# A change to a kernel

A Trainium2 kernel in raw Bass. Each change is traced through the code before it is run; then its result is given, and at the end why.

## The inputs

From the reference program:

~~~python
kernel_name = 'mk_adaln_d1_jaxref_r8_0dc757'
~~~

The reference program's inputs, by name, type and shape:

~~~text
L0_attn_x: float32 [8, 512, 256]
L0_attn_w_in: float32 [1280, 256]
L0_attn_w_out: float32 [256, 256]
L0_ffn_w_gate_up: float32 [2048, 256]
L0_ffn_w_proj: float32 [256, 1024]
L0_c: float32 [8, 256]
L0_wmod: float32 [256, 1536]
~~~

## The kernel

This version passes the check below. Parts that the changes do not touch are left out, as marked.

~~~python
import numpy as np
import concourse.bass as bass
from concourse import mybir
from contextlib import ExitStack
def adaln_attention_ffn_kernel(nc, x, w_in, w_out, w_gate_up, w_proj, c, wmod, gate_rows, out):
    fp32, fp16, bf16, i32 = mybir.dt.float32, mybir.dt.float16, mybir.dt.bfloat16, mybir.dt.int32
    ALU, ACT, AX = mybir.AluOpType, mybir.ActivationFunctionType, mybir.AxisListType
    P = 128
    B, S, D = x.shape
    HID = w_gate_up.shape[0] // 2
    NT = S // P
    NC = D // P
    NM = w_in.shape[0] // P
    NH = HID // P
    HEADS, CHUNK, GROUP = 16, 64, 64
    HD = D // HEADS
# ... lines 17 to 26 left out
    Q, K, V, A, G = range(5)
    ORDER = [2 * kind + h for kind in (A, K, V, G, Q) for h in range(NC)]
    SA, CA, GA, SB, CB, GB = range(6)
    ctx = ExitStack()
    with ctx:
        def sb(name, shape, dt=fp32):
            return ctx.enter_context(nc.sbuf_tensor(name, shape, dt))
        def sem(name):
            return ctx.enter_context(nc.semaphore(name))
        x_all = sb("x_all", [P, B, NT, D])
        ident = sb("ident", [P, P])
        ident16 = sb("ident16", [P, P], bf16)
        ones = sb("ones", [P, P])
# ... lines 40 to 42 left out
        win_hi = sb("win_hi", [P, NC, NM * P], fp16)
        win_lo = sb("win_lo", [P, NC, NM * P], fp16)
        woutT = sb("woutT", [P, NC, D])
        wguT = sb("wguT", [P, NC, 2 * HID], bf16)
        wprojT = sb("wprojT", [P, NH, D], bf16)
# ... lines 48 to 50 left out
        cols_f = sb("cols_f", [P, B, 2 * NC + 3])
        one_col = sb("one_col", [P, 3])
# ... lines 53 to 55 left out
        WU, WP = 2 * HID // P * D, D // P * HID
        WUNIT = 2 * S
        wraw = sb("wraw", [P, WU + WP])
# ... lines 59 to 75 left out
        w_peak = sb("w_peak", [P, 1])
        w_peak1 = sb("w_peak1", [1, 1])
# ... lines 78 to 84 left out
        xn2 = ffn_in[:, 0].rearrange("p (t d) -> p t d", d=D)
        h1 = sb("h1", [P, NC, S])
        h1_hi = sb("h1_hi", [P, NC, S], fp16)
        h1_lo = sb("h1_lo", [P, NC, S], fp16)
        h2 = ffn_in[:, 1].rearrange("p (c s) -> p c s", s=S)
        h2_hi = ffn_in[:, 2, 0:S].bitcast(fp16).rearrange("p (c s) -> p c s", s=S)
        h2_lo = ffn_in[:, 2, S:2 * S].bitcast(fp16).rearrange("p (c s) -> p c s", s=S)
        now_h1 = sb("now_h1", [P, 2 * NC])
        now_p = sb("now_p", [P, NM])
        now_f = sb("now_f", [P, 2 * NC + 3])
        decay = sb("decay", [P, NC, S])
        kv = sb("kv", [P, NC, S])
        v_t = sb("v_t", [P, NC, S])
        query = sb("query", [P, 2, NC * S])
        q_t = query[:, 0].rearrange("p (c s) -> p c s", s=S)
        q_sq = query[:, 1].rearrange("p (c s) -> p c s", s=S)
        gate = sb("gate", [P, NC, S])
# ... lines 102 to 104 left out
        memory = recur[:, 1].rearrange("p (c s) -> p c s", s=S)
        gv = recur[:, 2].rearrange("p (c s) -> p c s", s=S)
        QH = P // HD
# ... lines 108 to 116 left out
        ffn_g = sb("ffn_g", [P, NT, D])
        hidden_all = sb("hidden_all", [P, 2, 6 * S])
        hid_hl = hidden_all[:, :, :].rearrange("p a b -> p (a b)")[:, 0:8 * S].bitcast(fp16).rearrange(
            "p (m t k c) -> p m t k c", m=NH, t=NT, k=2)
        pick = sb("pick", [P, 2, P])
        late = wraw[:, :].rearrange("p (n s) -> p n s", s=S)
# ... lines 123 to 137 stand in the diff
                return wguT[:, k, 4 * n * P:4 * (n + 1) * P]
            first = 4 * (n - 4) + 2 * k
            return wprojT[:, first:first + 2, :].rearrange("p t d -> p (t d)")
        wmod_sb = ffn_in[:, :, :].rearrange("p a b -> p (a b)").rearrange("p (n m) -> p n m", m=6 * D)
# ... lines 142 to 146 left out
        ring = [ctx.enter_context(nc.psum_tensor(f"ring{n}", [P, S], fp32)) for n in range(4)]
        turn = [ctx.enter_context(nc.psum_tensor(f"turn{n}", [P, S], fp32)) for n in range(NC)]
        rows = [ctx.enter_context(nc.psum_tensor(f"rows{n}", [P, S], fp32)) for n in range(2)]
# ... lines 150 to 153 left out
        stored = sem("stored")
        blocks_ok = sem("blocks_ok")
        ident_ok, consts_ok, sel_ok = sem("ident_ok"), sem("consts_ok"), sem("sel_ok")
        c_silu, cT_ps, cT_ok, mod_ps, mod_ok = sem("c_silu"), sem("cT_ps"), sem("cT_ok"), sem("mod_ps"), sem("mod_ok")
        gc_ok = sem("gc_ok")
        gates_stored, gates_in = sem("gates_stored"), [sem("ga_in"), sem("gb_in")]
        peak_ok, peaks_ps, cols_ok = sem("peak_ok"), sem("peaks_ps"), sem("cols_ok")
        row_scales, win_scaled = sem("row_scales"), [sem("win_scaled_v"), sem("win_scaled_s")]
        win_ps, winhi_ok, winlo_ok = sem("win_ps"), sem("winhi_ok"), sem("winlo_ok")
        wout_ps, woutT_ok = sem("wout_ps"), sem("woutT_ok")
        v_setup = sem("v_setup")
        gc_steps = sem("gc_steps")
# ... lines 166 to 172 stand in the diff
        t1_ps, t2_ps = sem("t1_ps"), sem("t2_ps")
        h1_act, h1_ok, h2_act, h2_ok = sem("h1_act"), sem("h1_ok"), sem("h2_act"), sem("h2_ok")
        proj_ps, proj_read = sem("proj_ps"), sem("proj_read")
        nowp_ok, nowh_ok, nowf_ok = sem("nowp_ok"), sem("nowh_ok"), sem("nowf_ok")
        kv_ok, gated_ok = sem("kv_ok"), sem("gated_ok")
        v_at = sem("v_at")
        qsum_ps, qms_ok, seed_ok, newton, qrs_ok, qrs_ps, q_scaled = (
            sem("qsum_ps"), sem("qms_ok"), sem("seed_ok"), sem("newton"), sem("qrs_ok"), sem("qrs_ps"), sem("q_scaled"))
        qwide_ok = sem("qwide_ok")
        y_ok, wo_ps, x1_ok, wga_ok = sem("y_ok"), sem("wo_ps"), sem("x1_ok"), sem("wga_ok")
        gate_ps, up_ps, silu_ok, hid_ok = sem("gate_ps"), sem("up_ps"), sem("silu_ok"), sem("hid_ok")
        hi_ok, lo_ok = sem("hi_ok"), sem("lo_ok")
        h2_last = sem("h2_last")
        gram_ps, hms_ok, hrs_ok = sem("gram_ps"), sem("hms_ok"), sem("hrs_ok")
        down_ps, f_scaled, out_ok, last_out = sem("down_ps"), sem("f_scaled"), sem("out_ok"), sem("last_out")
# ... lines 188 to 200 stand in the diff
            def load_wmod(n):
                sp.dma_start(wmod_sb[:, :, n * S:(n + 1) * S],
                             wmod[:, n * S:(n + 1) * S].rearrange("(n p) m -> p n m", p=P)).then_inc(wmod_in[n], 16)
            sp.dma_start(c_sb[:, :], c).then_inc(c_in, 16)
            sp.dma_start(win[:, :, :], w_in.rearrange("(n p) m -> p n m", p=P)).then_inc(win_in, 16)
# ... lines 206 to 217 left out
            for n in range(2):
                sp.wait_ge(gc_ok, n + 1)
                sp.dma_start(gate_rows[n], gclamp[:, n]).then_inc(gates_stored, 16)
                sp.wait_ge(gates_stored, 16 * (n + 1))
                sp.dma_start(gates[:, n, :, :].rearrange("p b d -> p (b d)"),
                             gate_rows[n].rearrange("b d -> (b d)").partition_broadcast(P)).then_inc(gates_in[n], 16)
            x_rows = out.rearrange("b (n p) m -> b p n m", p=P)
            with sp.Fori(0, B - 1) as b:
# ... lines 226 to 235 stand in the diff
            return x_all[:, bass.ds(b, 1)].rearrange("p b n m -> p (b n) m")
        def row_of(table, b):
            if isinstance(b, int):
                return table[:, b]
            return table[:, bass.ds(b, 1)].rearrange("p b n -> p (b n)")
        def gate_of(b, which):
            if isinstance(b, int):
                return gates[:, which, b:b + 1]
            return gates[:, which, bass.ds(b, 1)]
# ... lines 245 to 333 left out
        def _(act):
# ... lines 335 to 345 left out
            def win_high(j):
                kind = WIN_ORDER[j]
                act.wait_ge(win_ps, j + 1)
                act.activation(win_hi[:, :, 2 * kind * P:2 * (kind + 1) * P].rearrange("p c (m k) -> p m c k", k=P),
                               win_bank[j][:, :].rearrange("p (m c k) -> p m c k", c=NC, k=P),
                               ACT.Copy).then_inc(winhi_ok, 1)
# ... lines 352 to 361 stand in the diff
                    ins = act.activation(wscale[u][:, k * S:(k + 1) * S], banks[k][:, :], ACT.Copy)
                ins.then_inc(wscale_ok, 1)
# ... lines 364 to 370 stand in the diff
                               scale=now[:, h:h + 1]).then_inc(done, 1)
                act.activation(hh_hi[:, h], turn[h][:, :], ACT.Identity, bias=now[:, NC + h:NC + h + 1],
                               scale=now[:, h:h + 1]).then_inc(done, 1)
            def take(now, table, b, done):
                act.activation(now[:, :], row_of(table, b), ACT.Copy).then_inc(done, 1)
            def modulate1(b):
                if not isinstance(b, int) or b > 0:
                    take(now_h1, cols_h1, b, nowh_ok)
                    act.wait_ge(nowh_ok, b)
# ... lines 380 to 409 stand in the diff
                        modulate_half(n - T2_AT + 1, h2, h2_hi, now_f, h2_act)
            def query_ms(b):
                act.wait_ge(qsum_ps, b + 1)
                act.activation(q_nms[:, :], rows[0][:, 0:QN], ACT.Identity, bias=one_col[:, 2:3], scale=-0.5 / HD)
                act.activation(q_ms[:, :], rows[0][:, 0:QN], ACT.Identity, bias=one_col[:, 1:2],
                               scale=1.0 / HD).then_inc(qms_ok, 1)
            def query_widen(b):
                act.wait_ge(qrs_ok, b + 1)
                act.activation(q_rs_wide[:, :].rearrange("p (q e) -> p q e", e=HD),
                               q_rs[:, :].unsqueeze(2).to_broadcast([P, QN, HD]), ACT.Copy).then_inc(qwide_ok, 1)
            def silu(f, m):
                act.wait_ge(gate_ps, f * NH + m + 1)
                act.activation(silu_g[:, m % 2], ring[2 * ((m + 1) % 2)][:, :], ACT.Silu,
                               scale=now_f[:, 2 * NC:2 * NC + 1]).then_inc(silu_ok, 1)
            def high(f, m):
# ... lines 425 to 433 stand in the diff
                        query_ms(b)
                    if m == WIDEN_AT and b is not None:
                        query_widen(b)
                high(f, NH - 1)
                if following is not None:
                    modulate1(following)
                if not isinstance(f, int) or f < B - 1:
                    act.wait_ge(hid_ok, (f + 1) * NH)
                    act.wait_ge(hms_ok, f + 1)
                    take(now_f, cols_f, f + 1, nowf_ok)
            mod_rows(0)
            for j in range(5):
                win_high(j)
# ... lines 447 to 493 stand in the diff
            projections(B - 1, B - 2)
            ffn(B - 2, B - 1)
            act.wait_ge(nowf_ok, B)
            act.wait_ge(t2_ps, B)
# ... lines 498 to 500 left out
        def _(dve):
# ... lines 502 to 563 left out
            def normalise(k, b, dst, tiles=range(NT), after=0, signal=False):
                dve.wait_ge(ln_rstd[k], b + 1 + after)
                for t in tiles:
                    ins = dve.tensor_scalar(dst[:, t], x_of(b)[:, t], meanvar[:, k, t, 0:1], rstd[:, k, t:t + 1],
                                            ALU.subtract, ALU.mult)
                if signal or tiles[-1] == NT - 1:
                    ins.then_inc(ln_xn[k], 1)
            def low_parts(n, hh, hh_hi, hh_lo, act_done, done, halves=range(NC)):
                for h in halves:
                    dve.wait_ge(act_done, (n * NC + h + 1) * 2)
                    dve.tensor_tensor(hh_lo[:, h], hh[:, h], hh_hi[:, h], ALU.subtract).then_inc(done, 1)
            def recurrence_prefix(b):
                for h in range(NC):
                    dve.wait_ge(proj_read, b * NM + h + 1)
                    dve.tensor_scalar(decay[:, h], decay[:, h], 0.5, 0.5, ALU.mult, ALU.add).then_inc(v_at, 1)
                    dve.wait_ge(v_at, b * V_AT + 4 * h + 1)
                    dve.tensor_scalar(decay[:, h], decay[:, h], 0.6, 0.9995, ALU.max, ALU.min).then_inc(v_at, 1)
                    dve.wait_ge(v_at, b * V_AT + 4 * h + 2)
                    dve.tensor_scalar(restart[:, h, 0:S:CHUNK], decay[:, h, 0:S:CHUNK], 1.0 / GUARD, None,
# ... lines 583 to 589 stand in the diff
                for h in range(NC):
                    dve.wait_ge(kv_ok, b * NC + h + 1)
# ... lines 592 to 600 stand in the diff
                                  ALU.bitwise_xor).then_inc(seed_ok, 1)
            def gate_half(b, h):
                if h == 0:
                    dve.wait_ge(proj_read, b * NM + 8)
                    dve.wait_ge(v_at, b * V_AT + 6 * NC)
# ... lines 606 to 637 left out
            def hidden(f, m):
                dve.wait_ge(silu_ok, f * NH + m + 1)
                dve.wait_ge(up_ps, f * NH + m + 1)
                dve.scalar_tensor_tensor(hid[:, m], ring[2 * ((m + 1) % 2) + 1][:, :],
                                         now_f[:, 2 * NC + 1:2 * NC + 2], silu_g[:, m % 2],
                                         ALU.mult, ALU.mult).then_inc(hid_ok, 1)
            def low(f, m):
# ... lines 645 to 652 stand in the diff
                    ins = dve.tensor_tensor_reduce(
                        out=gram, in0=gram,
# ... lines 655 to 669 stand in the diff
            first_ln(0)
            dve.wait_ge(mod_ok, 1)
# ... lines 672 to 684 left out
            def win_low(j):
# ... lines 686 to 688 left out
                dve.tensor_tensor(win_lo[:, :, at].rearrange("p c (m k) -> p m c k", k=P),
                                  win_bank[j][:, :].rearrange("p (m c k) -> p m c k", c=NC, k=P),
                                  win_hi[:, :, at].rearrange("p c (m k) -> p m c k", k=P),
                                  ALU.subtract).then_inc(winlo_ok, 1)
            for j in range(3):
                win_low(j)
            low_parts(0, h1, h1_hi, h1_lo, h1_act, h1_ok)
# ... lines 696 to 702 stand in the diff
                link(dve.tensor_tensor(mag, mag, scl, ALU.mult))
                link(dve.scalar_tensor_tensor(mag.bitcast(i32), w.bitcast(i32), SIGNS, mag.bitcast(i32),
                                              ALU.bitwise_and, ALU.bitwise_or))
                dve.tensor_tensor(mag, mag, w, ALU.subtract).then_inc(tern_ok, 1)
            def ffn_tiles(f, b=None, following=None, first=False):
                for m in range(NH):
# ... lines 709 to 711 left out
                    if 1 <= m <= NC and b is not None:
                        gate_half(b, m - 1)
                    if m == GW_AT and b is not None:
# ... lines 715 to 720 stand in the diff
                        normalise(0, following, xn1, range(XN_TILES))
                low(f, NH - 1)
                if following is not None:
                    normalise(0, following, xn1, range(XN_TILES, NT))
# ... lines 725 to 765 left out
            for h in range(NC):
                gate_half(0, h)
# ... lines 768 to 773 stand in the diff
            modulation_powers(1)
# ... lines 775 to 799 stand in the diff
            query_scale(1)
            combine(1)
            hidden_squares(0)
            low_parts(2, h1, h1_hi, h1_lo, h1_act, h1_ok)
# ... lines 804 to 809 left out
            for n in range(2):
                tiles = range(2 * n, 2 * n + 2)
                first_residual(f, (n,))
                dve.wait_ge(x1_ok, 2 * f + n + 1)
# ... lines 814 to 822 stand in the diff
                dve.tensor_scalar(dst[:, 1], turn[1][:, :], now_f[:, 1:2], now_f[:, NC + 1:NC + 2],
                                  ALU.mult, ALU.add).then_inc(h2_last, 1)
            low_parts(f, h2, h2_hi, h2_lo, h2_act, h2_ok, range(1))
            dve.wait_ge(h2_last, 2)
            dve.tensor_tensor(h2_lo[:, 1], h2[:, 1], h2_hi[:, 1], ALU.subtract).then_inc(h2_ok, 1)
# ... lines 828 to 838 stand in the diff
            pe.wait_ge(c_silu, 1)
            for h in range(NC):
                mm = pe.transpose(turn[0][:, h * B:(h + 1) * B], c_act[:, h * P:(h + 1) * P], ident[0:B, 0:B])
            mm.then_inc(cT_ps, 1)
# ... lines 843 to 865 left out
            def turn_tokens(src, done, tiles=range(NT)):
                for h in range(NC):
                    for t in tiles:
                        mm = pe.transpose(turn[h][:, t * P:(t + 1) * P], src[:, t, h * P:(h + 1) * P], ident[:, :])
                if tiles[-1] == NT - 1:
                    mm.then_inc(done, 1)
            def ln_turn1(b):
                pe.wait_ge(ln_xn[0], b + 1)
                turn_tokens(xn1, t1_ps)
# ... lines 875 to 903 stand in the diff
                    for h in range(NC):
                        at = (j * NC + h) * QH
                        mm = pe.matmul(rows[0][:, at:at + QH], q_sq[:, h, j * P:(j + 1) * P], head_sum[:, :],
                                       start=True, stop=True)
                mm.then_inc(qsum_ps, 1)
# ... lines 909 to 926 left out
            def gate_up(f, m, b=None):
                if m < 2 and b is not None:
                    pe.wait_ge(proj_read, b * NM + 8 + 2 * m)
                if m >= 2:
                    pe.wait_ge(silu_ok, f * NH + m - 1)
                    pe.wait_ge(hid_ok, f * NH + m - 1)
                for which, done in ((0, gate_ps), (1, up_ps)):
                    k, at = 0, (which * NH + m) * P
                    for h in range(NC):
                        if m == 0 and which == 0:
                            pe.wait_ge(h2_ok, f * NC + h + 1)
                        for r in (h2_hi, h2_lo):
                            mm = pe.matmul(ring[2 * ((m + 1) % 2) + which][:, :], wguT[:, h, at:at + P], r[:, h, :],
                                           start=(k == 0), stop=(k == 3))
                            k += 1
                    mm.then_inc(done, 1)
            def square_sums(n):
                for t in (2 * n, 2 * n + 1):
                    for m in range(NH):
                        mm = pe.matmul(ring[n][:, (t % 2) * 2 * P:(t % 2 + 1) * 2 * P], hid_hl[:, m, t, 0],
# ... lines 947 to 966 stand in the diff
                for k in range(2):
                    for j in range(4):
                        if n < 4:
                            at = n * WUNIT + j * D + k * P
                        else:
                            at = WU + (j % 2) * HID + (4 * (n - 4) + 2 * k + j // 2) * P
                        mm = pe.transpose(banks[k][:, j * P:(j + 1) * P], wraw[:, at:at + P], ident[:, :])
                mm.then_inc(wraw_ps, 1)
            def mean_unit(u, banks):
                pe.wait_ge(wmag_ok, u + 1)
                for k in range(2):
                    mm = pe.matmul(banks[k][:, :], block_mean[:, :], wmag[u][:, k * S:(k + 1) * S], start=True, stop=True)
                mm.then_inc(wmean_ps, 1)
# ... lines 980 to 988 stand in the diff
                for u in range(4):
                    for j in range(8):
                        at = (u * 8 + j) * 2
                        mm = pe.matmul(turn[0][:, at:at + 2], wscale[u][:, j * P:(j + 1) * P], ident16[:, 0:P:GROUP],
                                       start=True, stop=True)
                mm.then_inc(scales_ps, 1)
# ... lines 995 to 1008 left out
            pe.wait_ge(mod_ok, 1)
            turn_win(4)
            ln_turn1(0)
# ... lines 1012 to 1062 stand in the diff
                for m in range(NC):
                    mm = pe.transpose(ring[0][:, h * D + m * P:h * D + (m + 1) * P], wout[:, m, h * P:(h + 1) * P],
                                      ident[:, :])
            mm.then_inc(wout_ps, 1)
# ... lines 1067 to 1094 stand in the diff
                project(b, b - 1)
                for m in range(NH):
                    gate_up(b - 1, m, b)
                    if m == QSUM_AT:
# ... lines 1099 to 1103 left out
            attend_and_expand(B - 1)
            query_spread(B - 1)
            down(B - 2, (0, 1))
# ... lines 1107 to 1124 stand in the diff
    import numpy as _np
    import concourse.bacc as _bacc
    from concourse import mybir as _mybir
# ... lines 1128 to 1141 left out
~~~

## The check

Each version is built for the chip and then run in the instruction-level simulator with its race detector on. The run must end, and the outputs must be finite and agree with the reference within bounds. A version can fail by a data race, a semaphore race, a deadlock, NaN or inf, wrong values, a read of memory that it has not written, or a refusal by the build. The simulator fills memory that was never written with NaN and refuses most reads of bytes that still belong to an earlier tile.

## Change 1, to the kernel above

~~~diff
--- before.py
+++ after.py
@@ -123,15 +123,16 @@
         hid = late[:, 0:NH]
         silu_g = late[:, NH:NH + 2]
         hid_ms, hid_rs = late[:, NH + 3, 0:NT], late[:, NH + 3, NT:2 * NT]
-        w_bf = hidden_all[:, 0].bitcast(bf16)
         UNITS = (0, 2, 1, 3, 4, 5)
-        def unit_spaces(u):
+        def unit_raw(u, k):
             n = UNITS[u]
-            if n < 4:
-                return [wraw[:, n * WUNIT + k * S:n * WUNIT + (k + 1) * S].bitcast(bf16) for k in range(2)]
-            return [wraw[:, WU + k * HID + (n - 4) * S:WU + k * HID + (n - 3) * S].bitcast(bf16) for k in range(2)]
-        wide = [unit_spaces(u) for u in range(6)]
-        wmag, wscale = [part[0] for part in wide], [part[1] for part in wide]
+            at = n * WUNIT + k * S if n < 4 else WU + k * HID + (n - 4) * S
+            return wraw[:, at:at + S].bitcast(bf16)
+        def unit_space(at):
+            return hidden_all[:, at // (6 * S), at % (6 * S):at % (6 * S) + S].bitcast(bf16)
+        w_bf = [unit_space(at * S) for at in (0, 1, 2, 3, 8, 9)]
+        wmag = [unit_raw(u, 0) for u in range(4)] + [unit_space(at * S) for at in (10, 11)]
+        wscale = [unit_raw(u, 1) for u in range(6)]
         def unit_target(u, k):
             n = UNITS[u]
             if n < 4:
@@ -166,7 +167,7 @@
         wraw_ps, wbf_ok, wmag_ok = sem("wraw_ps"), sem("wbf_ok"), sem("wmag_ok")
         wmean_ps, wscale_ok = sem("wmean_ps"), sem("wscale_ok")
         tern_ok, wsum_ps, wT_ok = sem("tern_ok"), sem("wsum_ps"), sem("wT_ok")
-        scales_ps = sem("scales_ps")
+        scales_ps, nowf_first = sem("scales_ps"), sem("nowf_first")
         wpk_ok, wpk_ps = sem("wpk_ok"), sem("wpk_ps")
         ln_own, ln_agg, ln_stats, ln_rstd, ln_xn = (
             [sem(f"{name}{k + 1}") for k in range(2)] for name in ("ln_own", "ln_agg", "ln_stats", "ln_rstd", "ln_xn"))
@@ -188,13 +189,17 @@
         WIN_ORDER = (A, K, V, G, Q)
         win_bank = ring[0:4] + rows[0:1]
         mod_bank = (rows[0], rows[1], rows[1])
+        last_bank = rows[0:2] + ring[2:4]
         STEPS = 4
+        LAST_TILES = ((0, 2), (2, 1), (3, 1))
         T2_AT = 6
         QSUM_AT = 0
         XN_AT, XN_TILES = 5, 2
         WIDEN_AT = 6
         GW_AT = 4
         LN_AT = 2
+        TERN_AT, SUM_AT = (1, 3), (3, 5)
+        TARGET_BANKS = (turn, turn, rows, rows, rows, rows)
         block = ctx.enter_context(nc.Block())
         @block.sync
         def _(sp):
@@ -226,10 +231,11 @@
                 sp.wait_ge(out_ok, b + 1)
                 sp.dma_start(x_rows[bass.ds(b, 1)].rearrange("b p n m -> p (b n) m"),
                              x_all[:, bass.ds(b, 1)].rearrange("p b n m -> p (b n) m")).then_inc(stored, 16)
-            for n in range(2):
+            for n, (first, count) in enumerate(LAST_TILES):
+                at = slice(first, first + count)
                 sp.wait_ge(last_out, n + 1)
-                sp.dma_start(x_rows[B - 1][:, 2 * n:2 * n + 2], x_all[:, B - 1, 2 * n:2 * n + 2]).then_inc(stored, 16)
-            sp.wait_ge(stored, 16 * (B + 1))
+                sp.dma_start(x_rows[B - 1][:, at], x_all[:, B - 1, at]).then_inc(stored, 16)
+            sp.wait_ge(stored, 16 * (B - 1 + len(LAST_TILES)))
         def x_of(b):
             if isinstance(b, int):
                 return x_all[:, b]
@@ -352,10 +358,9 @@
             def round_unit(u, banks):
                 act.wait_ge(wraw_ps, u + 1)
                 for k in range(2):
-                    act.activation(w_bf[:, u * WUNIT + k * S:u * WUNIT + (k + 1) * S], banks[k][:, :],
-                                   ACT.Copy).then_inc(wbf_ok, 1)
+                    act.activation(w_bf[u][:, k * S:(k + 1) * S], banks[k][:, :], ACT.Copy).then_inc(wbf_ok, 1)
                 act.wait_ge(wbf_ok, 2 * u + 2)
-                act.activation(wmag[u], w_bf[:, u * WUNIT:(u + 1) * WUNIT], ACT.Abs, scale=2.0).then_inc(wmag_ok, 1)
+                act.activation(wmag[u], w_bf[u], ACT.Abs, scale=2.0).then_inc(wmag_ok, 1)
             def scale_unit(u, banks):
                 act.wait_ge(wmean_ps, u + 1)
                 for k in range(2):
@@ -364,7 +369,7 @@
             def store_unit(u):
                 act.wait_ge(wsum_ps, u + 1)
                 for k in range(2):
-                    ins = act.activation(unit_target(u, k), rows[k][:, :], ACT.Copy)
+                    ins = act.activation(unit_target(u, k), TARGET_BANKS[u][k][:, :], ACT.Copy)
                 ins.then_inc(wT_ok, 1)
             def modulate_half(h, hh, hh_hi, now, done):
                 act.activation(hh[:, h], turn[h][:, :], ACT.Identity, bias=now[:, NC + h:NC + h + 1],
@@ -380,30 +385,31 @@
                 act.wait_ge(t1_ps, b + 1)
                 for h in range(NC):
                     modulate_half(h, h1, h1_hi, now_h1, h1_act)
-            def projections(b, f=None, between=None):
-                if isinstance(b, int) and b == 0:
-                    act.wait_ge(cols_ok, 2)
+            def evacuate(b, n):
+                m = ORDER[n]
+                kind, h = m // NC, m % NC
+                act.wait_ge(proj_ps, b * NM + n + 1)
+                src, scale = ring[n % 4][:, :], now_p[:, m:m + 1]
+                if kind == A:
+                    ins = act.activation(decay[:, h], src, ACT.Tanh, bias=one_col[:, 0:1], scale=scale)
+                elif kind == K:
+                    ins = act.activation(kv[:, h], src, ACT.Tanh, scale=scale)
+                elif kind == V:
+                    ins = act.activation(v_t[:, h], src, ACT.Copy, scale=scale)
+                elif kind == G:
+                    ins = act.activation(gate[:, h], src, ACT.Tanh, scale=scale)
+                else:
+                    act.activation(q_sq[:, h], src, ACT.Square, scale=scale)
+                    ins = act.activation(q_t[:, h], src, ACT.Copy, scale=scale)
+                ins.then_inc(proj_read, 1)
+            def take_projection_scales(b):
                 take(now_p, cols_p, b, nowp_ok)
                 act.wait_ge(nowp_ok, b + 1)
-                for n, m in enumerate(ORDER):
-                    kind, h = m // NC, m % NC
-                    act.wait_ge(proj_ps, b * NM + n + 1)
-                    src, scale = ring[n % 4][:, :], now_p[:, m:m + 1]
-                    if kind == A:
-                        ins = act.activation(decay[:, h], src, ACT.Tanh, bias=one_col[:, 0:1], scale=scale)
-                    elif kind == K:
-                        ins = act.activation(kv[:, h], src, ACT.Tanh, scale=scale)
-                    elif kind == V:
-                        ins = act.activation(v_t[:, h], src, ACT.Copy, scale=scale)
-                    elif kind == G:
-                        ins = act.activation(gate[:, h], src, ACT.Tanh, scale=scale)
-                    else:
-                        act.activation(q_sq[:, h], src, ACT.Square, scale=scale)
-                        ins = act.activation(q_t[:, h], src, ACT.Copy, scale=scale)
-                    ins.then_inc(proj_read, 1)
-                    if between is not None:
-                        between(n)
-                    if f is not None and T2_AT - 1 <= n < T2_AT - 1 + NC:
+            def projections(b, f):
+                take_projection_scales(b)
+                for n in range(NM):
+                    evacuate(b, n)
+                    if T2_AT - 1 <= n < T2_AT - 1 + NC:
                         if n == T2_AT - 1:
                             act.wait_ge(nowf_ok, f + 1)
                             act.wait_ge(t2_ps, f + 1)
@@ -425,9 +431,11 @@
                 act.wait_ge(hid_ok, f * NH + m + 1)
                 act.activation(hid_hl[:, m, :, 0], hid[:, m].rearrange("p (t c) -> p t c", c=P),
                                ACT.Copy).then_inc(hi_ok, 1)
-            def ffn(f, b=None, following=None):
+            def ffn(f, b=None, following=None, first=False):
                 for m in range(NH):
                     silu(f, m)
+                    if first and m in SUM_AT:
+                        store_unit(4 + SUM_AT.index(m))
                     if m >= 1:
                         high(f, m - 1)
                     if m == QSUM_AT and b is not None:
@@ -447,47 +455,51 @@
             act.wait_ge(cols_ok, 1)
             modulate1(0)
             mod_rows(1)
-            def first_units(n):
+            act.wait_ge(cols_ok, 2)
+            take_projection_scales(0)
+            for n in range(NM):
+                evacuate(0, n)
                 if n == 3:
                     round_unit(0, rows)
                 elif n == 6:
                     round_unit(1, rows)
-            def later_units(n):
-                if n == 0:
-                    store_unit(0)
-                elif n == 1:
-                    store_unit(1)
-                elif n == 2:
-                    round_unit(4, rows)
-                elif n == 3:
-                    scale_unit(4, rows)
-                elif n == 4:
-                    round_unit(5, rows)
-                elif n == 5:
-                    scale_unit(5, rows)
-                    act.wait_ge(cols_ok, 2 + NC + 1)
-                    take(now_f, cols_f, 0, nowf_ok)
-                elif n == 7:
-                    store_unit(2)
-                elif n == 8:
-                    store_unit(3)
-            projections(0, between=first_units)
             mod_rows(2)
             query_ms(0)
             scale_unit(0, ring[2:4])
             scale_unit(1, ring[0:2])
+            modulate1(1)
             round_unit(2, ring[2:4])
             act.wait_ge(wout_ps, 1)
             act.activation(woutT[:, :, :].rearrange("p c m -> p (c m)"), ring[0][:, :], ACT.Copy, scale=0.5).then_inc(woutT_ok, 1)
             scale_unit(2, rows)
+            round_unit(3, turn)
             query_widen(0)
-            modulate1(1)
-            round_unit(3, ring[2:4])
-            scale_unit(3, ring[0:2])
-            projections(1, 0, between=later_units)
-            store_unit(4)
-            store_unit(5)
-            ffn(0, 1, 2)
+            take_projection_scales(1)
+            for n in range(8):
+                evacuate(1, n)
+            scale_unit(3, rows)
+            for n in range(8, NM):
+                evacuate(1, n)
+            store_unit(0)
+            act.wait_ge(gc_ok, 2)
+            act.wait_ge(peaks_ps, 2)
+            round_unit(4, rows)
+            store_unit(1)
+            scale_unit(4, rows)
+            act.wait_ge(cols_ok, 2 + NC)
+            take(now_f, cols_f, 0, nowf_first)
+            act.wait_ge(nowf_first, 1)
+            act.wait_ge(t2_ps, 1)
+            for h in range(NC):
+                modulate_half(h, h2, h2_hi, now_f, h2_act)
+            round_unit(5, rows)
+            scale_unit(5, rows)
+            store_unit(2)
+            store_unit(3)
+            act.wait_ge(cols_ok, 2 + NC + 1)
+            act.activation(now_f[:, 2 * NC:], cols_f[:, 0, 2 * NC:], ACT.Copy).then_inc(nowf_ok, 1)
+            act.wait_ge(nowf_ok, 1)
+            ffn(0, 1, 2, first=True)
             with act.Fori(2, B - 1) as i:
                 projections(i, i - 1)
                 ffn(i - 1, i, i + 1)
@@ -583,7 +595,7 @@
                                       ALU.mult).then_inc(v_at, 1)
                     dve.wait_ge(v_at, b * V_AT + 4 * h + 3)
                     dve.tensor_tensor_scan(prefix[:, h], decay[:, h], restart[:, h], 0.0, ALU.mult, ALU.max).then_inc(v_at, 1)
-            def recurrence(b):
+            def key_value(b):
                 for h in range(NC):
                     dve.wait_ge(proj_read, b * NM + 5 + h)
                     dve.tensor_tensor(kv[:, h], kv[:, h], v_t[:, h], ALU.mult).then_inc(kv_ok, 1)
@@ -592,9 +604,13 @@
                     if h == 0:
                         dve.wait_ge(v_at, b * V_AT + 4 * NC)
                     dve.scalar_tensor_tensor(kv[:, h], prefix[:, h], 1.0, kv[:, h], ALU.min, ALU.mult).then_inc(v_at, 1)
+            def memory_scan(b, h):
+                dve.wait_ge(v_at, b * V_AT + 4 * NC + h + 1)
+                dve.tensor_tensor_scan(memory[:, h], decay[:, h], kv[:, h], 0.0, ALU.mult, ALU.add).then_inc(v_at, 1)
+            def recurrence(b):
+                key_value(b)
                 for h in range(NC):
-                    dve.wait_ge(v_at, b * V_AT + 4 * NC + h + 1)
-                    dve.tensor_tensor_scan(memory[:, h], decay[:, h], kv[:, h], 0.0, ALU.mult, ALU.add).then_inc(v_at, 1)
+                    memory_scan(b, h)
             def query_seed(b):
                 dve.wait_ge(qms_ok, b + 1)
                 dve.tensor_scalar(seed[:, :], q_ms[:, :].bitcast(i32), 1, -1, ALU.logical_shift_right,
@@ -645,8 +661,8 @@
                 dve.wait_ge(hi_ok, f * NH + m + 1)
                 dve.tensor_tensor(hid_hl[:, m, :, 1], hid[:, m].rearrange("p (t c) -> p t c", c=P),
                                   hid_hl[:, m, :, 0], ALU.subtract).then_inc(lo_ok, 1)
-            def hidden_squares(f):
-                for t in range(NT):
+            def hidden_squares(f, tiles=range(NT)):
+                for t in tiles:
                     if t % 2 == 0:
                         dve.wait_ge(gram_ps, f * 2 + t // 2 + 1)
                     gram = ring[t // 2][:, (t % 2) * 2 * P:(t % 2 + 1) * 2 * P]
@@ -655,15 +671,18 @@
                         in1=pick[:, :, :].rearrange("p k c -> p (k c)"), scale=1.0,
                         scalar=now_f[:, 2 * NC + 2:2 * NC + 3], op0=ALU.mult, op1=ALU.add,
                         accum_out=hid_ms[:, t:t + 1])
-                ins.then_inc(hms_ok, 1)
-            def scale_ffn(f, tiles=range(NT)):
+                if tiles[-1] == NT - 1:
+                    ins.then_inc(hms_ok, 1)
+            def scale_tile(f, t, src):
+                g = gate_of(f, 1).rearrange("p b d -> p (b d)")
+                dve.scalar_tensor_tensor(ffn_g[:, t], src, hid_rs[:, t:t + 1], g, ALU.mult,
+                                         ALU.mult).then_inc(f_scaled, 1)
+            def scale_ffn(f):
                 dve.wait_ge(hrs_ok, f + 1)
-                for t in tiles:
+                for t in range(NT):
                     if t % 2 == 0:
                         dve.wait_ge(down_ps, f * NT + t + 2)
-                    g = gate_of(f, 1).rearrange("p b d -> p (b d)")
-                    dve.scalar_tensor_tensor(ffn_g[:, t], rows[t // 2][:, (t % 2) * D:(t % 2 + 1) * D],
-                                             hid_rs[:, t:t + 1], g, ALU.mult, ALU.mult).then_inc(f_scaled, 1)
+                    scale_tile(f, t, rows[t // 2][:, (t % 2) * D:(t % 2 + 1) * D])
             def first_ln(b):
                 ln_statistics(0, b)
             dve.wait_ge(x_in[0], 16)
@@ -696,7 +715,7 @@
             for j in range(3, 5):
                 win_low(j)
             def ternary(u):
-                w, mag, scl = w_bf[:, u * WUNIT:(u + 1) * WUNIT], wmag[u], wscale[u]
+                w, mag, scl = w_bf[u], wmag[u], wscale[u]
                 dve.wait_ge(wscale_ok, u + 1)
                 link(dve.tensor_scalar(scl, scl, SCALE_MIN, None, ALU.max))
                 link(dve.tensor_tensor(mag, mag, scl, ALU.is_gt))
@@ -715,6 +734,8 @@
                         gate_weights(b)
                     if first and m == LN_AT:
                         first_ln(following)
+                    if first and m in TERN_AT:
+                        ternary(4 + TERN_AT.index(m))
                     if m >= 1:
                         low(f, m - 1)
                     if following is not None and m == XN_AT:
@@ -768,6 +789,7 @@
             normalise(0, 1, xn1)
             query_seed(0)
             ternary(0)
+            low_parts(1, h1, h1_hi, h1_lo, h1_act, h1_ok)
             dve.wait_ge(mod_ok, 3)
             modulation_peaks(1)
             ternary(1)
@@ -775,25 +797,24 @@
             for h in range(NC):
                 dve.tensor_tensor(cols_f[:, :, h], modT[:, 6 + h], s2, ALU.mult)
                 dve.tensor_tensor(cols_f[:, :, NC + h], modT[:, 4 + h], s2, ALU.mult).then_inc(cols_ok, 1)
-            low_parts(1, h1, h1_hi, h1_lo, h1_act, h1_ok)
             query_scale(0)
             dve.wait_ge(gates_in[0], 16)
             dve.wait_ge(woutT_ok, 1)
             gate_weights(0)
             combine(0)
-            ternary(2)
+            recurrence_prefix(1)
             first_residual(0)
             second_ln(0)
+            ternary(2)
+            normalise(1, 0, xn2)
             ternary(3)
-            normalise(1, 0, xn2)
+            low_parts(0, h2, h2_hi, h2_lo, h2_act, h2_ok)
             peak_of_scales()
-            recurrence_prefix(1)
+            key_value(1)
             scale_peak()
+            memory_scan(1, 0)
             hidden_powers()
-            ternary(4)
-            low_parts(0, h2, h2_hi, h2_lo, h2_act, h2_ok)
-            ternary(5)
-            recurrence(1)
+            memory_scan(1, 1)
             for b in range(2, B):
                 dve.wait_ge(x_in[b], 16)
             ffn_tiles(0, 1, 2, first=True)
@@ -814,9 +835,10 @@
                 for t in tiles:
                     ln_tile(1, f, t)
                 ln_combine(1, f, tiles)
-            hidden_squares(f - 1)
             for n in range(2):
-                normalise(1, f, xn2, range(2 * n, 2 * n + 2), after=n, signal=True)
+                tiles = range(2 * n, 2 * n + 2)
+                normalise(1, f, xn2, tiles, after=n, signal=True)
+                hidden_squares(f - 1, tiles)
             dve.wait_ge(t2_ps, f + 1)
             dve.wait_ge(nowf_ok, f + 1)
             for dst in (h2, h2_hi):
@@ -828,11 +850,14 @@
             scale_ffn(f - 1)
             ffn_tiles(f)
             hidden_squares(f)
-            for n in range(2):
-                scale_ffn(f, range(2 * n, 2 * n + 2))
-                dve.wait_ge(f_scaled, f * NT + 2 * n + 2)
-                xs = x_all[:, f, 2 * n:2 * n + 2]
-                dve.tensor_tensor(xs, xs, ffn_g[:, 2 * n:2 * n + 2], ALU.add).then_inc(last_out, 1)
+            dve.wait_ge(hrs_ok, f + 1)
+            for first, count in LAST_TILES:
+                for t in range(first, first + count):
+                    dve.wait_ge(down_ps, f * NT + t + 1)
+                    scale_tile(f, t, last_bank[t][:, 0:D])
+                dve.wait_ge(f_scaled, f * NT + first + count)
+                xs = x_all[:, f, first:first + count]
+                dve.tensor_tensor(xs, xs, ffn_g[:, first:first + count], ALU.add).then_inc(last_out, 1)
         @block.tensor
         def _(pe):
             pe.wait_ge(ident_ok, 1)
@@ -875,29 +900,26 @@
             def ln_turn2(b):
                 pe.wait_ge(ln_xn[1], b + 1)
                 turn_tokens(xn2, t2_ps)
-            def project(b, f=None, sums=True, between=None):
-                if sums:
-                    pe.wait_ge(hms_ok, b - 1)
-                for n, m in enumerate(ORDER):
-                    if f is None and n != 9:
-                        pe.wait_ge(winlo_ok, n + 1 if n < 4 else 5 if n == 8 else 4)
-                    if n == T2_AT and f is not None:
+            def project_tile(b, n):
+                m, k = ORDER[n], 0
+                for h in range(NC):
+                    if n == 0:
+                        pe.wait_ge(h1_ok, b * NC + h + 1)
+                    w_hi, w_lo = win_hi[:, h, m * P:(m + 1) * P], win_lo[:, h, m * P:(m + 1) * P]
+                    for w, r in ((w_hi, h1_hi), (w_hi, h1_lo), (w_lo, h1_hi)):
+                        mm = pe.matmul(ring[n % 4][:, :], w, r[:, h, :], start=(k == 0), stop=(k == 5))
+                        k += 1
+                mm.then_inc(proj_ps, 1)
+            def project(b, f):
+                pe.wait_ge(hms_ok, b - 1)
+                for n in range(NM):
+                    if n == T2_AT:
                         ln_turn2(f)
                     if n >= 4:
                         pe.wait_ge(proj_read, b * NM + n - 3)
-                    elif n >= 2 and f is not None:
+                    elif n >= 2:
                         pe.wait_ge(x1_ok, f * 2 + n - 1)
-                    k = 0
-                    for h in range(NC):
-                        if n == 0:
-                            pe.wait_ge(h1_ok, b * NC + h + 1)
-                        w_hi, w_lo = win_hi[:, h, m * P:(m + 1) * P], win_lo[:, h, m * P:(m + 1) * P]
-                        for w, r in ((w_hi, h1_hi), (w_hi, h1_lo), (w_lo, h1_hi)):
-                            mm = pe.matmul(ring[n % 4][:, :], w, r[:, h, :], start=(k == 0), stop=(k == 5))
-                            k += 1
-                    mm.then_inc(proj_ps, 1)
-                    if between is not None:
-                        between(n)
+                    project_tile(b, n)
             def query_sums(b):
                 pe.wait_ge(proj_read, b * NM + NM)
                 for j in range(NT):
@@ -947,20 +969,19 @@
                                        hid_hl[:, m, t].rearrange("p k c -> p (k c)"),
                                        start=(m == 0), stop=(m == NH - 1))
                 mm.then_inc(gram_ps, 1)
-            def down(f, tiles):
+            def down_part(f, t, m, dst):
+                for part in range(2):
+                    mm = pe.matmul(dst, hid_hl[:, m, t, part], wprojT[:, m, :],
+                                   start=(m == 0 and part == 0), stop=(m == NH - 1 and part == 1))
+                if m == NH - 1:
+                    mm.then_inc(down_ps, 1)
+            def down(f, tiles, parts=range(NH)):
                 for t in tiles:
-                    n = t // 2
-                    k = 0
-                    for m in range(NH):
+                    for m in parts:
                         if t == 0 and m in (0, NH - 2, NH - 1):
                             done = max(m + 1, NH - 2)
                             pe.wait_ge(lo_ok, f * NH + done)
-                        for part in range(2):
-                            mm = pe.matmul(rows[n][:, (t % 2) * D:(t % 2 + 1) * D],
-                                           hid_hl[:, m, t, part], wprojT[:, m, :],
-                                           start=(k == 0), stop=(k == 2 * NH - 1))
-                            k += 1
-                    mm.then_inc(down_ps, 1)
+                        down_part(f, t, m, rows[t // 2][:, (t % 2) * D:(t % 2 + 1) * D])
             def turn_unit(u, banks):
                 n = UNITS[u]
                 pe.wait_ge(wu_in if n < 4 else wp_in, 16)
@@ -980,9 +1001,9 @@
             def sum_unit(u):
                 pe.wait_ge(tern_ok, u + 1)
                 for k in range(2):
-                    pe.matmul(rows[k][:, :], ident16[:, :], w_bf[:, u * WUNIT + k * S:u * WUNIT + (k + 1) * S],
-                              start=True, stop=False)
-                    mm = pe.matmul(rows[k][:, :], ident16[:, :], wmag[u][:, k * S:(k + 1) * S], start=False, stop=True)
+                    bank, at = TARGET_BANKS[u][k], slice(k * S, (k + 1) * S)
+                    pe.matmul(bank[:, :], ident16[:, :], w_bf[u][:, at], start=True, stop=False)
+                    mm = pe.matmul(bank[:, :], ident16[:, :], wmag[u][:, at], start=False, stop=True)
                 mm.then_inc(wsum_ps, 1)
             def gather_scales():
                 pe.wait_ge(tern_ok, 4)
@@ -1012,51 +1033,30 @@
             pe.wait_ge(cols_ok, 1)
             modulation(1)
             pe.wait_ge(sel_ok, 2)
-            def first_units(n):
+            pe.wait_ge(blocks_ok, 3)
+            pe.wait_ge(mod_ok, 2)
+            for n in range(NM):
+                if n < 4 or n == 8:
+                    pe.wait_ge(winlo_ok, 5 if n == 8 else n + 1)
+                if n >= 4:
+                    pe.wait_ge(proj_read, n - 3)
+                project_tile(0, n)
                 if n == 2:
                     pe.wait_ge(winlo_ok, 5)
                     turn_unit(0, rows)
                 elif n == 5:
-                    pe.wait_ge(wmag_ok, 1)
+                    pe.wait_ge(wbf_ok, 2)
                     turn_unit(1, rows)
-            def later_units(n):
-                if n == 0:
-                    pe.wait_ge(wT_ok, 1)
-                    sum_unit(1)
-                elif n == 1:
-                    pe.wait_ge(wT_ok, 2)
-                    turn_unit(4, rows)
-                elif n == 2:
-                    mean_unit(4, rows)
-                elif n == 3:
-                    pe.wait_ge(wscale_ok, 5)
-                    turn_unit(5, rows)
-                    gather_scales()
-                elif n == 4:
-                    mean_unit(5, rows)
-                    pe.wait_ge(wpk_ok, 1)
-                    pe.transpose(turn[0][0:1, 128:256], w_peak[:, :], ident[:, :]).then_inc(wpk_ps, 1)
-                elif n == 5:
-                    pe.wait_ge(wpk_ok, 2)
-                    pe.matmul(turn[0][:, 256:257], ones[0:1, :], w_peak1[:, :], start=True, stop=True).then_inc(wpk_ps, 1)
-                    pe.wait_ge(wpk_ok, 3)
-                elif n == 6:
-                    pe.wait_ge(wscale_ok, 6)
-                    sum_unit(2)
-                elif n == 7:
-                    pe.wait_ge(wT_ok, 3)
-                    sum_unit(3)
-            pe.wait_ge(blocks_ok, 3)
-            pe.wait_ge(mod_ok, 2)
-            project(0, sums=False, between=first_units)
-            pe.wait_ge(wmag_ok, 2)
+            pe.wait_ge(wbf_ok, 4)
             modulation(2)
             pe.wait_ge(proj_read, 8)
             mean_unit(0, ring[2:4])
+            pe.wait_ge(proj_read, NM)
             query_sums(0)
             mean_unit(1, ring[0:2])
             pe.wait_ge(wscale_ok, 1)
             turn_unit(2, ring[2:4])
+            ln_turn1(1)
             pe.wait_ge(wscale_ok, 2)
             pe.wait_ge(wout_in, 16)
             for h in range(NC):
@@ -1067,28 +1067,63 @@
             pe.wait_ge(qms_ok, 1)
             pe.wait_ge(mod_ok, 3)
             mean_unit(2, rows)
-            ln_turn1(1)
-            turn_unit(3, ring[2:4])
+            pe.wait_ge(h1_act, 2 * NC * 2)
+            turn_unit(3, turn)
+            pe.wait_ge(woutT_ok, 1)
+            for n in range(2):
+                project_tile(1, n)
             pe.wait_ge(wscale_ok, 3)
             turn_modulation(1)
-            pe.wait_ge(h1_act, 2 * NC * 2)
+            pe.wait_ge(wbf_ok, 6)
+            for n in range(2, 4):
+                project_tile(1, n)
+            pe.wait_ge(wbf_ok, 8)
             query_spread(0)
-            pe.wait_ge(woutT_ok, 1)
-            mean_unit(3, ring[0:2])
+            for n in range(4, 8):
+                pe.wait_ge(proj_read, NM + n - 3)
+                project_tile(1, n)
+            pe.wait_ge(cols_ok, 2 + NC)
+            mean_unit(3, rows)
+            pe.wait_ge(proj_read, NM + 8)
             output_projection(0)
-            pe.wait_ge(cols_ok, 2 + NC)
+            for n in range(8, NM):
+                project_tile(1, n)
             sum_unit(0)
             pe.wait_ge(wscale_ok, 4)
-            project(1, 0, sums=False, between=later_units)
-            pe.wait_ge(wT_ok, 4)
-            sum_unit(4)
-            pe.wait_ge(wT_ok, 5)
-            sum_unit(5)
+            turn_unit(4, rows)
+            pe.wait_ge(wT_ok, 1)
+            sum_unit(1)
+            mean_unit(4, rows)
+            pe.wait_ge(wT_ok, 2)
+            ln_turn2(0)
+            pe.wait_ge(wscale_ok, 5)
+            turn_unit(5, rows)
+            mean_unit(5, rows)
+            pe.wait_ge(wscale_ok, 6)
+            sum_unit(2)
+            pe.wait_ge(wT_ok, 3)
+            sum_unit(3)
+            pe.wait_ge(h2_act, 2 * NC)
+            gather_scales()
+            for m in range(NH):
+                if m == NH // 2:
+                    pe.wait_ge(wT_ok, 4)
+                gate_up(0, m, 1)
+                if m == 0:
+                    pe.wait_ge(wpk_ok, 1)
+                    pe.transpose(turn[0][0:1, 128:256], w_peak[:, :], ident[:, :]).then_inc(wpk_ps, 1)
+                    pe.wait_ge(wT_ok, 4)
+                    query_sums(1)
+                elif m == 1:
+                    pe.wait_ge(wpk_ok, 2)
+                    pe.matmul(turn[0][:, 256:257], ones[0:1, :], w_peak1[:, :], start=True, stop=True).then_inc(wpk_ps, 1)
+                elif m in SUM_AT:
+                    if m == SUM_AT[0]:
+                        pe.wait_ge(qms_ok, 2)
+                    else:
+                        pe.wait_ge(wT_ok, 5)
+                    sum_unit(4 + SUM_AT.index(m))
             pe.wait_ge(wT_ok, 6)
-            for m in range(NH):
-                gate_up(0, m, 1)
-                if m == QSUM_AT:
-                    query_sums(1)
             ffn_out(0, 1)
             output_projection(1)
             def attend_and_expand(b):
@@ -1107,18 +1142,28 @@
             output_projection(B - 1)
             square_sums(0)
             square_sums(1)
-            down(B - 2, (2, 3))
             for n in range(2):
                 pe.wait_ge(ln_xn[1], B + n)
                 turn_tokens(xn2, t2_ps, range(2 * n, 2 * n + 2))
+                if n == 0:
+                    down(B - 2, (2,), range(NH // 2))
+            down(B - 2, (2,), range(NH // 2, NH))
+            down(B - 2, (3,))
             for m in range(NH):
                 if m == 1:
                     pe.wait_ge(hms_ok, B - 1)
                 gate_up(B - 1, m)
-            down(B - 1, (0,))
+            f = B - 1
+            pe.wait_ge(lo_ok, f * NH + NH - 2)
+            for t in range(2):
+                for m in range(NH - 2):
+                    down_part(f, t, m, last_bank[t][:, 0:D])
+            pe.wait_ge(lo_ok, f * NH + NH)
             square_sums(0)
             square_sums(1)
-            down(B - 1, (1, 2, 3))
+            for t in range(NT):
+                for m in range(NH - 2 if t < 2 else 0, NH):
+                    down_part(f, t, m, last_bank[t][:, 0:D])
 _INS = ['L0_attn_x', 'L0_attn_w_in', 'L0_attn_w_out', 'L0_ffn_w_gate_up', 'L0_ffn_w_proj', 'L0_c', 'L0_wmod']
 _OUTS = [((8, 512, 256), 'float32')]
 def kernel(**inputs):
~~~

### Trace

1. Hunks in order.
- Views: `w_bf` becomes six views of `hidden_all`, `wmag[4:6]` moves there, and `TARGET_BANKS` is new.
- Semaphore `nowf_first` is new; `last_bank`, `LAST_TILES`, `TERN_AT` and `SUM_AT` are new.
- SP: three final stores instead of two.
- ACT: `projections` splits into `evacuate` and `take_projection_scales`; the setup is reordered; `now_f` for batch 0 is filled in two parts.
- DVE: recurrence is split, `low_parts(1)` comes earlier, ternary 4 and 5 move inside `ffn_tiles`, and the last tiles are scaled singly.
- PE: `project_tile` and `down_part` are new; rows and turn banks are reassigned; the tail is rearranged.

2. Spaces. `WUNIT=2*S=1024`, and four gate/up units imply WU=4096, HID=1024, NH=8, WP=2048. `hidden_all` has 12 blocks of 512 fp32. `w_bf` takes blocks 0-3, 8 and 9; `wmag[4:6]` takes 10 and 11. As bf16, each block holds 1024 elements, one unit. `hid_hl` takes blocks 0-7, so ternary 4 and 5 can overlap `high` and `low`. Blocks 0-3 are read by `sum_unit(0..3)`, all queued on PE before `gate_up(0,0)`, whose `gate_ps` gates the first `high`. The spaces are disjoint where they must be.

3. Does `late` overwrite live raw space? `hid` is blocks 0-7 of `wraw`, and `silu_g` is 8 and 9. `wscale[4]` is at WU+1024, block 10; `wscale[5]` is block 11. `silu` writes block 8 or 9 after gate_up, which follows `turn_unit(5)`. `gather_scales` reads wscale 0-3 before gate_up. `hid_ms` in block 11 is written after ternary(5) on the same DVE queue. Closed. Other occupants of hidden blocks 8-11 lie in lines left out; ACT waits `gc_ok, 2` and `peaks_ps, 2` before writing them.

4. Can early projection of batch 1 destroy batch 0? Tile 0 waits `h1_ok` 3 and 4, made by `low_parts(1)`, which DVE issues after batch 0's recurrence and `gate_half`. Thus decay, kv, v_t and gate are finished with in the printed uses. The Q tiles 8 and 9 follow `output_projection(0)` on PE, while `q_t` is consumed before its combined input. `q_sq` was read by `query_sums(0)`. The early tiles stop exactly before the live query.

5. Ring banks for batch 1. Tiles 0 and 1 use ring 0 and 1: `woutT_ok>=1` and `wscale_ok>=2` release them. Tiles 2 and 3 use ring 2 and 3 after `wbf_ok>=6`. Tiles 4-7 wait proj_read 11-14. `proj_read>=18` clears ring 2 and 3 for the output projection. Tiles 8 and 9 reuse ring 0 and 1, read at 15 and 16. No overwrite.

6. Turn banks. `ln_turn1(1)` is read by four h1 activations; `h1_act>=8` precedes `turn_unit(3, turn)`, and `wbf_ok>=8` precedes query spread. Sum 0 follows output projection; sum 1 waits `wT_ok>=1`; ln_turn2 waits 2; gather waits `h2_act>=4`. Rows: mean 3 waits `cols_ok>=4`, turn 4 waits `wscale_ok>=4`, turn 5 waits 5, sum 2 waits 6, sum 3 waits `wT_ok>=3`, and query_sums waits 4. The Trainium skill's PSUM page states that two engines in one bank and quadrant collide even when both read; these waits separate each printed pair. The exact banks of `turn_modulation` and `query_spread` are left out.

7. Could setup deadlock? ACT waits `t1_ps>=2`; PE needs wscale 1, already issued, and DVE's normalise of batch 1, which precedes ternary(0). ACT scale 3 waits wmean 4; PE reaches it after tiles 4-7, which ACT has been evacuating. ACT's wait `t2_ps>=1` needs wT 2 and normalise(1,0); both stores precede it. ACT then waits `cols_ok>=5` before any silu. The DVE path needs wpk_ps 2, which PE issues after gate_up(0,1); m=0 and m=1 need no silu. `query_sums(1)` needs proj_read 20, already made. The chain opens.

8. Ternary inside FFN: DVE issues ternary 4 at m=1 and 5 at m=3. PE sums at m=3 and 5; ACT stores at the same m after its silu. Sum 4 waits qms 2, from ACT m=0. Sum 5 waits wT 5. `wT_ok>=6` precedes ffn_out. First gate weights need wT 2; m=4 onward needs 4, also already waited at m=0. Both cover the targets.

9. Does the early `take(now_f, cols_f, 0, nowf_first)` read unwritten columns? It copies `2*NC+3=7` columns after cols_ok 4. Printed DVE code has written columns 0-3 by then. The last three are copied again after count 5: `cols_f[:, 0, 2 * NC:]`. Whether they hold an earlier value is decided by lines left out: `modulation_powers`, `hidden_powers` and the initial writes. An unwritten value would be NaN and count as a failure. The later rewrite closes the numerical use, but not that first read. Ordering with the later DVE write closes through `h2_act`, waited by low_parts before `hidden_powers`. This is a real residue, not an established fault.

10. The tail. Down tile 2 of batch 6 runs m 0-3, then transposes to turn, then m 4-7; tile 3 starts only afterwards in that bank. The last batch uses rows 0 and 1 for partial tiles 0 and 1, ring 2 and 3 for 2 and 3. Each open group owns a bank, so the Trainium skill's PSUM zero-region warning about two open groups is met. `lo_ok` reaches NH before ring 0 and 1 become gram banks. `down_ps` rises t=0 to 3, matching `f*NT+t+1`.

11. Stores: seven in the loop plus three; final count 160, all distinct tile ranges. `f_scaled` thresholds add 2, 3 and 4, and last_out reaches 3. `hidden_squares` signals only when its range ends at tile 3.

12. `v_at` stays at eight prefix increments, two kv, two memory and two from `combine`; `memory_scan(1,0)` and `(1,1)` keep their order, with only peak work between them. `nowf_first` leaves `nowf_ok` at one for batch 0.

13. The printed buffers, banks and counts close. The riskiest access is the seven-column copy in step 9; its second copy and the h2_act order close value use and race, while its initial bytes remain undecided. The forecast is a pass, with an unwritten read as the main alternative.

Verdict before the run: it passes the check (chance of passing: 60 in 100).

### Result

The version read memory that it had not written, or went out of bounds.

~~~text
RuntimeError: Attempt to read data for sbuf tensor cols_f (id: 21) accessed memory that's partially uninitialized
~~~

## Trying a fix

Step 9 names this fault. The message's `cols_f` is the source of `take(now_f, cols_f, 0, nowf_first)`: seven columns are read at `cols_ok` 4, when only columns 0-3 are written. The early copy must stop at `2 * NC`; the later copy already supplies the last three.

~~~diff
--- before.py
+++ after.py
@@ -488,5 +488,5 @@
             scale_unit(4, rows)
             act.wait_ge(cols_ok, 2 + NC)
-            take(now_f, cols_f, 0, nowf_first)
+            act.activation(now_f[:, 0:2 * NC], cols_f[:, 0, 0:2 * NC], ACT.Copy).then_inc(nowf_first, 1)
             act.wait_ge(nowf_first, 1)
             act.wait_ge(t2_ps, 1)
~~~

The early copy now reads only the four columns that `cols_ok` 4 covers, and `modulate_half` uses no others. The copy after `cols_ok` 5 fills the rest before `silu`. No count, space or wait changes. The main risk is a later fault that this stop hid, such as a race or deadlock in the reordered setup, the new bank assignments or the tail, where left-out lines limit the check. Chance of passing: 77 in 100.

The patched version passed the check.

The run confirms that narrowing the early copy to `0:2 * NC` is enough for this check; the patched version was not run on a chip. The patch cures the fault by removing the unwritten read. It adds no wait and gives up nothing of the change: the early modulation still starts at `cols_ok` 4, and the last three columns still come with the later copy. The reordered waits, the new banks and the tail passed only together.

## Why change 1 failed

The rule comes from the check: a copy such as this one that reads bytes never written is refused, even when a later copy replaces the value. Before the change, `now_f` for batch 0 was taken once, after `act.wait_ge(cols_ok, 2 + NC + 1)`, so the table was complete. By the code, a chip would copy stale bytes into the last three columns, and the second copy replaces them before `silu` or `hidden` reads them.

The trace in hindsight. Step 9 found the exact access and asked the right question, but left it open. It said itself that the second copy protects the value used and not the first read, yet it did not count the unwritten read as the likely outcome.

The printed code pointed the other way. The new `act.activation(now_f[:, 2 * NC:], cols_f[:, 0, 2 * NC:], ACT.Copy)` waits for one more `cols_ok`, so the last three columns were expected only then. The step also stated that `h2_act` orders the read before `hidden_powers`, the likely writer. That closes the race and at the same time means that this write cannot come first. The printed wait moved from `2 + NC + 1` to `2 + NC` while the read kept its full width.

Step 13 carried this over as an alternative instead of the leading fault. A smaller slip is in step 12: `hidden_powers()`, not peak work, stands between `memory_scan(1, 0)` and `memory_scan(1, 1)`; `scale_peak()` comes before both. The order of the two scans is kept all the same. The other counts recheck, and the patched version passed with them: 160 for the stores, eight prefix steps on `v_at`, and blocks 10 and 11 for `wscale[4]` and `wscale[5]`.

To carry over. When a change moves a copy ahead of the wait that completed its source table, compare the columns copied with those written at the new count. A later copy over the same destination makes the value right but does not make the first read legal for a checker of unwritten memory.
